# A change to a kernel

A Trainium2 kernel in raw Bass. Each change is traced through the code before it is run; then its result is given, and at the end why.

## The inputs

From the reference program:

~~~python
kernel_name = 'mk_decoder_postln_d1_seqx_r2_44c2c3'
~~~

The reference program's inputs, by name, type and shape:

~~~text
x: float32 [2, 1024, 512]
ctx_1024: float32 [2, 2048, 512]
L0_attn_Wq: float32 [512, 512]
L0_attn_bq: float32 [512]
L0_attn_Wk: float32 [512, 512]
L0_attn_bk: float32 [512]
L0_attn_Wv: float32 [512, 512]
L0_attn_bv: float32 [512]
L0_attn_Wo: float32 [512, 512]
L0_attn_bo: float32 [512]
L0_xattn_wq: float32 [512, 512]
L0_xattn_wk: float32 [512, 512]
L0_xattn_wv: float32 [512, 512]
L0_xattn_wo: float32 [512, 512]
L0_xattn_bo: float32 [512]
L0_ffn_router_w: float32 [512, 8]
L0_ffn_router_b: float32 [8]
L0_ffn_w1: float32 [8, 512, 1024]
L0_ffn_b1: float32 [8, 1024]
L0_ffn_w2: float32 [8, 1024, 512]
L0_ffn_b2: float32 [8, 512]
~~~

## The kernel

This version passes the check below. Parts that the changes do not touch are left out, as marked.

~~~python
import itertools
import numpy as np
from contextlib import ExitStack
import concourse.bass as bass
from concourse import mybir
F32 = mybir.dt.float32
F32R = mybir.dt.float32r
I32 = mybir.dt.int32
U32 = mybir.dt.uint32
ALU = mybir.AluOpType
ACT = mybir.ActivationFunctionType
AX = mybir.AxisListType
P = 128
B, T, M, D = 2, 1024, 2048, 512
H, DH = 16, 32
HG = P // DH
NG = H // HG
NC = D // P
# ... lines 19 to 23 left out
HT = NT // NH
# ... lines 25 to 37 left out
PASSES = 3
# ... lines 39 to 62 left out
        self.sem, self.value = sem, 0
class Signal:
    def __init__(self, on, by=1):
        self.on, self.sem, self.by, self.at = on, on.sem, by, {}
# ... lines 67 to 76 left out
    def wait_ge(self, sem, value):
        if self.seen.get(id(sem), 0) < value:
            self.seen[id(sem)] = value
            self.engine.wait_ge(sem, value)
class Steps:
    def __init__(self, engine, sem):
        self.engine, self.sem, self.value = engine, sem, 0
# ... lines 84 to 96 left out
def program(nc, t):
    ctx = ExitStack()
    with ctx:
# ... lines 100 to 169 left out
        before = put("before", [P, HT + 1, E])
# ... lines 171 to 178 left out
        w_parts = {"k": [put(f"wk_{p}", [P, NC, D], F32R) for p in ("hi", "lo")],
# ... lines 180 to 184 left out
        w_parts["q"] = [put(f"wq_{p}", [P, NC, D], F32R) for p in ("hi", "lo")]
# ... lines 186 to 189 left out
        w_parts["o"] = [put("wo_hi", [P, NC, D], F32R), Shelf(nc, wo_at)("wo_lo", [P, NC, D], F32R)]
# ... lines 191 to 203 left out
        kv, kv_part = put("kv", [P, NG, P + HG]), put("kv_part", [P, NG, P + 1])
# ... lines 205 to 212 left out
        w_raw = {"v": put("wv_raw", [P, NC, D]), "q": put("wq_raw", [P, NC, D]), "k": raw[1], "o": wo,
                 "ck": k_half, "cv": Shelf(nc, v_half_at)("xwv_raw", [P, NC, D])}
        w_parts["ck"], w_parts["cv"] = w_parts["k"], w_parts["v"]
        put = Shelf(nc, loop_base)
        w_parts["xq"] = [put("wxq_hi", [P, NC, D], F32R), Shelf(nc, wxq_at)("wxq_lo", [P, NC, D], F32R)]
# ... lines 218 to 249 left out
        stay_of = list(itertools.accumulate(int(i > 0 and turns[i - 1][0] != n) for i, (n, _) in enumerate(turns)))
# ... lines 251 to 268 left out
        w_in = {n: signal(f"w{n}_in", 16) for n in ("q", "o", "xq", "ck", "cv")}
# ... lines 270 to 275 left out
        chunk_lo, weight_lo = signals_on("sources_lo", 2)
        x_biased = signal("x_biased", HT)
        keys_summed, values_summed, queries_summed, kv_summed = signals_on("projections_summed", 4)
        keys_biased, keys_below, values_done, keys_done = signals_on("keys_values_done", 4)
        keys_exp, queries_above = signals_on("features_ready", 2)
# ... lines 281 to 321 left out
        b1_in = signal("b1_in", 16)
        tok_ready = signal("tok_ready")
        xg_in = signals("xg_in", NS, 16)
        xe_turned, xe_split_hi, xe_split = signal("xe_turned"), signal("xe_split_hi"), signal("xe_split")
        w1_split_hi, w2_split_hi = signals_on("experts_hi", 2)
        w1_split, w2_split = signals_on("experts_split", 2)
        up_summed, hid_done = signal("up_summed"), signal("hid_done")
        hid_split_hi, hid_split = signal("hid_split_hi"), signal("hid_split")
        down_summed, slot_out = signal("down_summed"), signal("slot_out", 16)
        eo_biased, eo_ready, slot_ready = signals_on("eo_done", 3)
        y_added = signal("y_added", 16)
        yf_in = signals("yf_in", PIECES_Y, 16)
        final_stats, final_root = signal("final_stats"), signal("final_root")
        final_act, final_dve = signal("final_act"), signal("final_dve")
        out_done = signals("out_done", 2, 16)
        dve_step, pool_step = (ctx.enter_context(nc.semaphore(n)) for n in ("dve_step", "pool_step"))
        signals_of = {
            "load_consts": lambda: (const_in, scratch_init),
            "load_bias": lambda n: (bias_in[n],),
            "load_first": lambda c: (x_first[c], wk_first[c]),
            "load_values": lambda c: (wv_first[c],),
            "load_weight": lambda n: (w_in[n],),
            "load_chunk": lambda m: (chunk_in[m % 2],),
            "fill_ones": lambda: (ones_set,),
            "store_ones": lambda: (ones_out,),
# ... lines 347 to 353 stand in the diff
            "mask_kv": lambda b: (kv_masked,),
            "heads": lambda b, n, p: (heads_summed, heads_scaled),
            "turn_heads": lambda b, n: (att_turned, att_t_hi, att_t_done),
            "project": lambda b, n: (projected, row_added),
            "norm1": lambda b, h: (x1_done,),
            "store_x1": lambda b, h: (x1_biased, x1_out[h]),
            "turn_x1": lambda b, h, k: (x1_turned, x1_t_hi, x1_t_done) if b else (x1_turned, x1_t_done),
            "x1_logits": lambda b, h: (x1_logits_summed, part_hi, part_out[part_slot["x1_logits", b, h]]),
            "xq": lambda b, h, g: (xq_summed, part_hi, part_lo, part_out[part_slot["xq", b, h, g]]),
            "ctx_k": lambda b, mc, u: (ctx_k_summed, part_hi, part_lo, part_out[part_slot["ctx_k", b, mc, u]]),
            "ctx_v": lambda b, mc, u: (ctx_v_summed, ctx_v_copied, v_out[u % 2]),
            "load_k": lambda stay, c, i: (k_in[stay % 2][c],),
            "load_q": lambda t, i: (q_in[t % PLACES],),
            "load_v": lambda stay, c: (v_in[c],),
            "one_rows": lambda i: (ones_in[i],),
            "load_fold": lambda: (fold_in,),
            "load_xwo": lambda: (xwo_in,),
            "zero_counts": lambda: (counts_zero,),
            "fold": lambda: (folds_summed, fold_copied, router_ready),
            "fold_turn": lambda: (folds_turned, folded),
            "max": lambda t, mc, k, j: (max_scored, max_taken),
            "shift_high": lambda t: (top_taken, top_hi),
            "shift_low": lambda t: (top_lo,),
            "shift": lambda t: (shift_turned, shift_copied),
            "load_shift": lambda t: (shift_in[t % PLACES],),
# ... lines 379 to 423 left out
        emptied_by = {
            "keys": keys_biased, "values": values_done, "queries": queries_above, "kv": kv_added,
            "heads": heads_scaled, "turn_heads": att_t_done, "project": row_added, "turn_x1": x1_t_done,
# ... lines 427 to 436 left out
        def do(stage, *key, ring=None):
            unit = (stage, *key)
            if ring is not None:
                take_bank(unit, ring.next())
            if stage in SHARED:
                s = len(part_slot) % 2
                part_slot[unit], part_before[unit], part_last[s] = s, part_last[s], unit
            plan.append(unit)
            for x in signals_of[stage](*key) if stage in signals_of else ():
                x.expect(unit if stage in SHARED and x in (part_hi, part_lo, *part_out) else key)
        def take_bank(unit, i):
            bank_of[unit], held_before[unit], holder[i] = i, holder.get(i), unit
# ... lines 449 to 451 left out
        class Ring:
            def __init__(self, *banks):
                self.banks, self.turn = banks, 0
            def next(self):
                self.turn += 1
                return self.banks[(self.turn - 1) % len(self.banks)]
        def emptied(unit):
            if unit[0] == "rows" and unit[-1] == LATE and unit[3] in BY_TENSOR:
                return x2_done[unit[1:-1]]
            return emptied_by[unit[0]][unit if unit[0] in SHARED else unit[1:]]
        def together(main, beside, beside_units, first, last):
            done = 0
            for i, _ in enumerate(main):
                while done < min(beside_units, beside_units * (i + 1 - first) // (last - first)):
                    next(beside, None)
                    done += 1
            for _ in beside:
                pass
        main_bank, side_bank = Ring(0, 1, 2, 3), Ring(4, 5, 6, 7)
        def load_chunk(m):
            if m < len(chunks):
                do("load_chunk", m)
        def split_chunk(m, c):
            if m < len(chunks):
                do("split_chunk", m, c)
        def fetch_x(b, h):
            if b < B:
                do("fetch_x", b, h)
        def linear_attention_sums(b):
# ... lines 481 to 494 stand in the diff
                    split_chunk(m + 1, n)
                    if m == 1:
                        do("split_weight", "o", n)
                    yield
                for g in range(NG):
                    do("queries", m, g, ring=main_bank)
                    yield
                    if g == 0:
                        for gg in range(NG):
                            do("kv", m, gg, ring=main_bank)
                        if h == NH - 1:
                            do("mask_kv", b)
                        if m == B * NH - 1:
                            do("load_weight", "ck")
                            do("load_weight", "cv")
                        yield
                    elif m == B * NH - 1 and g < NG - 1:
                        for c in range(NC):
                            do("split_weight", ("ck", "cv")[g - 1], c)
        SUM_UNITS = NH * (2 * HT + NG + 1)
        def attention_rows(b):
            def stage(n):
                if 2 <= n:
                    do("project", b, n - 2, ring=side_bank)
                if 1 <= n <= NT:
                    do("turn_heads", b, n - 1, ring=side_bank)
                if n < NT:
                    for pair in range(NG // 2):
                        do("heads", b, n, pair, ring=side_bank)
            def turn_x1(h, first):
                for k in (first, first + 1):
                    do("turn_x1", b, h, k, ring=side_bank)
# ... lines 527 to 535 left out
            stage(HT + 3)
            yield
            turn_x1(0, 2)
            do("store_x1", b, 0)
            fetch_x(b + 1, 0)
            stage(HT + 4)
            yield
            do("x1_logits", b, 0, ring=side_bank)
            do("xq", b, 0, 0, ring=side_bank)
            stage(HT + 5)
            yield
            do("norm1", b, 1)
            for g in range(1, NG):
                do("xq", b, 0, g, ring=side_bank)
                yield
            for k in (0, 2):
                turn_x1(1, k)
                yield
            do("store_x1", b, 1)
            fetch_x(b + 1, 1)
            do("x1_logits", b, 1, ring=side_bank)
            for g in range(NG):
                do("xq", b, 1, g, ring=side_bank)
                yield
        ROW_UNITS = NT + 2 + NG - 1 + 2 + NG
# ... lines 561 to 571 stand in the diff
                    i = main_bank.next()
                    take_bank(("ctx_v", b, mc, u), i)
# ... lines 574 to 580 stand in the diff
        MAX_UNITS = MCH * HT * HG
        max_bank = side_bank
        def maxima_of(t):
            for mc in range(MCH):
                for k in range(HT):
                    for j in range(HG):
                        do("max", t, mc, k, j, ring=max_bank)
                        if (mc, k, j) == (MCH - 1, HT - 1, HG - 1):
                            do("shift_high", t)
                        yield
        def shift_low(t):
            do("shift_low", t)
        def shift(t, ring):
            do("shift", t, ring=ring)
            do("load_shift", t)
        def load_k(stay, c):
            if stay < len(stays):
                for i in range(PARTS):
                    do("load_k", stay, c, i)
        def load_q(t):
            if t < len(turns):
                for i in range(PARTS + 1):
                    do("load_q", t, i)
        def load_v(stay, c):
            if stay < len(stays):
                do("load_v", stay, c)
        second_turn = maxima_of(1)
        def first_maxima():
            for i, _ in enumerate(maxima_of(0)):
# ... lines 610 to 615 stand in the diff
                if i == 4:
                    shift_low(0)
                if i == 12:
                    shift(0, side_bank)
                    for c in range(VQ):
                        load_v(0, c)
                yield
        def fetch_rows(b, h):
            yield WITHOUT_PE
            do("fetch_rows", b, h)
        def project_rows(b, h, part):
            for k in range(HT):
                yield WITH_PE
                do("rows", b, h, k, part, ring=next_s_bank)
        def fold_weights():
            yield WITH_PE
            do("fold", ring=next_s_bank)
            yield WITH_PE
            do("fold_turn", ring=next_s_bank)
        def begin_parts(b, h):
            take_bank(("parts", b, h), next_s_bank.next())
            do("parts_first", b, h)
        def rows_of(b, h):
            yield WITHOUT_PE
            do("fetch_parts", b, h)
            yield from project_rows(b, h, WHOLE)
            yield WITH_PE
            do("parts", b, h, ring=next_s_bank)
# ... lines 644 to 651 left out
            do("logits", b, h, ring=next_s_bank)
# ... lines 653 to 663 left out
            do("ranks", b, h, ring=next_s_bank)
# ... lines 665 to 672 left out
            do("table", b, h, ring=next_s_bank)
# ... lines 674 to 678 left out
        def start_side(generator):
            sides.append(generator)
            next_kind.append(next(generator))
        def side(*kinds):
            if not sides or next_kind[0] not in kinds:
                return False
            next_kind[0] = next(sides[0], None)
# ... lines 686 to 713 left out
        def denominators(until):
            pending.sort(key=lambda due: due[0])
            while pending and pending[0][0] <= until:
                _, t, s = pending.pop(0)
                if t not in den_begun:
                    take_bank(("den", t), DEN)
# ... lines 720 to 731 left out
        do("load_bias", "k")
        do("load_bias", "v")
        do("load_weight", "q")
        do("load_bias", "q")
        do("fill_ones")
        for c in range(NC):
            do("split_chunk", 0, c)
            do("split_weight", "k", c)
        for c in range(NC):
            do("split_weight", "v", c)
        load_chunk(1)
        do("load_weight", "o")
        do("load_bias", "o")
        do("load_weight", "xq")
        do("load_bias", "xo")
        do("store_ones")
        fetch_x(0, 0)
        fetch_x(0, 1)
        for _ in linear_attention_sums(0):
            pass
        together(linear_attention_sums(1), attention_rows(0), ROW_UNITS, 0, SUM_UNITS)
        together(context(0), attention_rows(1), ROW_UNITS, 0, CONTEXT_UNITS - 2 * NG)
        first_part = (*part_out, *v_out, *x1_out, ones_out, xq_summed, ctx_k_summed, ctx_v_summed, part_hi, part_lo,
                      ctx_v_copied, x_biased)
# ... lines 756 to 762 stand in the diff
        gates["loop"] = attention_end
        plan.append(("gate_loop", "loop"))
        context_end = [x.now() for x in (*part_out, *v_out, ctx_k_summed, ctx_v_summed, part_hi, part_lo, ctx_v_copied,
                                         max_taken, shift_copied)]
        key_loads, query_loads = [], []
        def loads_after_scores(t, s):
            stay = stay_of[t]
            if t == last_of[stay] and s % HT == HT - 1 and stay + 2 < len(stays):
                key_loads.extend((stay + 2, s // HT, i) for i in range(PARTS))
            for _ in range(1 if 0 < t < B * NG - 1 else PARTS):
                if key_loads:
                    do("load_k", *key_loads.pop(0))
            if s == MT - 1 and t + PLACES < len(turns):
                query_loads.extend((t + PLACES, i) for i in range(PARTS + 1))
            for _ in range(2):
                if query_loads:
                    do("load_q", *query_loads.pop(0))
        def second_stack():
            gates["second"] = context_end
            plan.append(("gate_second", "second"))
            do("one_rows", 1)
            query_loads.extend((2, i) for i in range(PARTS + 1))
            key_loads.extend((1, c, i) for c in range(MCH) for i in range(PARTS))
            do("zero_counts")
# ... lines 787 to 790 left out
        for s in range(2):
            for j in range(HG):
                do("score", 0, s, j, ring=next_score_bank)
# ... lines 794 to 802 left out
        def maxima(count):
            for _ in range(count):
                t, i = next(maxima_ahead, (None, None))
# ... lines 806 to 808 left out
        for turn, (n, h) in enumerate(turns):
            b, g = groups[n]
            stay = stay_of[turn]
            for s in range(0, MT, 2):
# ... lines 813 to 816 left out
                def scores(units):
                    for u in units:
                        if following[0] < len(turns):
                            do("score", following[0], following[1] + u // HG, u % HG, ring=next_score_bank)
# ... lines 821 to 832 left out
                if s == 0:
                    take_bank(("num", turn), NUM)
# ... lines 835 to 876 left out
        for k in range(HT):
            take_bank(("rows", b, h, k, LATE), next_s_bank.next())
# ... lines 879 to 899 left out
        do("logits", b, h, ring=next_s_bank)
# ... lines 901 to 904 left out
        do("ranks", b, h, ring=next_s_bank)
# ... lines 906 to 910 left out
        do("table", b, h, ring=next_s_bank)
# ... lines 912 to 919 left out
        def turn_xe(e, i):
            if e < E:
                do("turn_xe", e, i, ring=xe_ring)
# ... lines 923 to 930 left out
        take_bank(("up", 0, 0), up_ring.next())
# ... lines 932 to 934 left out
        take_bank(("up", 0, 1), up_ring.next())
# ... lines 936 to 942 left out
        for e in range(E):
# ... lines 944 to 950 left out
            for f in range(NF):
                do("up", e, f, ring=None if ("up", e, f) in bank_of else up_ring)
# ... lines 953 to 960 left out
            for i in range(NS):
                turn_xe(e + 1, i)
                gather(e + 2, i)
                do("down", e, i, ring=down_ring)
# ... lines 965 to 967 left out
        for i in range(NS):
# ... lines 969 to 976 left out
            do("finish", E - 1, i, ring=down_ring)
# ... lines 978 to 980 left out
        def three_passes(left, right):
            return [(a, b_) for c in range(NC) for a, b_ in ((left[0][:, c], right[0][:, c]),
                                                             (left[0][:, c], right[1][:, c]),
                                                             (left[1][:, c], right[0][:, c]))]
        def columns(parts, cols):
            return [part[:, :, cols] for part in parts]
        def chunk_columns(m, n):
            return columns(src_parts[m % 2], slice(n * P, (n + 1) * P))
# ... lines 989 to 999 left out
        def weight_free(name):
            last = B * NH - 1
            return {"ck": keys_summed, "cv": values_summed}[name][last, HT - 1]
# ... lines 1003 to 1013 left out
        def piece_y(q):
            first = q * TILES_Y % HALF_Y
            return yf_halves[q * TILES_Y // HALF_Y][:, first:first + TILES_Y, :]
        all_out_rows = t["out"].rearrange("b s d -> (b s) d")
        def out_rows(q):
            return all_out_rows[q * TILES_Y * P:(q + 1) * TILES_Y * P, :].rearrange("(n p) d -> p n d", p=P)
        def probs_before(t, s):
            earlier_step = t * MT + s - (13 if s % 2 else 5)
            return divmod(earlier_step, MT) if earlier_step >= 0 else None
        block = ctx.enter_context(nc.Block())
        @block.tensor
        def _(_eng):
            pe = Waits(nc.tensor)
            def free_bank(*unit):
                if held_before[unit]:
                    pe.wait_ge(*emptied(held_before[unit]))
                return bank(bank_of[unit])
            def accumulate(out, operands, start=True, stop=True):
                for n, (lhsT, rhs) in enumerate(operands):
                    done = nc.tensor.matmul(out, lhsT, rhs, start=start and n == 0,
                                            stop=stop and n == len(operands) - 1)
                return done
            def transpose_tile(out, row):
                for c in range(NC):
                    done = nc.tensor.transpose(out[:, tile_of(c)], row[:, tile_of(c)], identity[:, :])
# ... lines 1039 to 1053 stand in the diff
                for c in range(NC):
                    pe.wait_ge(*weight_lo["v", c])
                    done = accumulate(out, terms[c * PASSES:(c + 1) * PASSES], start=c == 0, stop=c == NC - 1)
                done.then_inc(values_summed.sem, 1)
            def queries(m, g):
                out = free_bank("queries", m, g)
                pe.wait_ge(*weight_lo["q", NC - 1])
                accumulate(out, three_passes(columns(w_parts["q"], tile_of(g)), src_parts[m % 2])) \
                    .then_inc(queries_summed.sem, 1)
            def kv_sums(m, g):
                out = free_bank("kv", m, g)
                pe.wait_ge(*keys_done[m, HT - 1])
                pe.wait_ge(*ones_set[()])
                accumulate(out[:, 0:P + 1], [(k_half[:, n, tile_of(g)], v_half[:, n, g, :]) for n in range(HT)]) \
                    .then_inc(kv_summed.sem, 1)
            def heads(b, n, pair):
                out = free_bank("heads", b, n, pair)
                pe.wait_ge(*kv_masked[b])
                pe.wait_ge(*queries_done[b * NH + n // HT, NG - 1])
                for k in range(2):
                    g = 2 * pair + k
                    done = accumulate(out[:, k * (P + HG):(k + 1) * (P + HG)], [(q_t[:, g, tile_of(n)], kv[:, g, :])])
                done.then_inc(heads_summed.sem, 1)
            def turn_heads(b, n):
                out = free_bank("turn_heads", b, n)
# ... lines 1079 to 1081 left out
            def project(b, n):
                out = free_bank("project", b, n)
                pe.wait_ge(*att_t_done[b, n])
                pe.wait_ge(*weight_lo["o", NC - 1])
                accumulate(out, three_passes(att_t, w_parts["o"])).then_inc(projected.sem, 1)
            def turn_x1(b, h, k):
                out = free_bank("turn_x1", b, h, k)
                pe.wait_ge(*x1_done[b, h])
                transpose_tile(out, x_nat[h][:, k, :]).then_inc(x1_turned.sem, 1)
            def xq(b, h, g):
                out = free_bank("xq", b, h, g)
                pe.wait_ge(*x1_t_done[b, h, HT - 1])
                if b:
                    pe.wait_ge(*weight_lo["xq", NC - 1])
                    accumulate(out, three_passes(columns(w_parts["xq"], tile_of(g)), x1_parts)) \
# ... lines 1097 to 1099 left out
                accumulate(out, [(wxq[:, c, tile_of(g)], x1_t[:, c, :]) for c in range(NC)]).then_inc(xq_summed.sem, 1)
# ... lines 1101 to 1104 left out
            def x1_logits(b, h):
                out = free_bank("x1_logits", b, h)
                pe.wait_ge(*x1_t_done[b, h, HT - 1])
                pe.wait_ge(*const_in[()])
                if b:
                    by_column_groups(out, [(router_pad[:, c, :], x1_parts[0][:, c, :].bitcast(F32)) for c in range(NC)],
                                     stop=False)
                    by_column_groups(out, [(router_pad[:, c, :], x1_parts[1][:, c, :].bitcast(F32)) for c in range(NC)],
                                     start=False).then_inc(x1_logits_summed.sem, 1)
                    return
                by_column_groups(out, [(router_pad[:, c, :], x1_t[:, c, :]) for c in range(NC)]) \
                    .then_inc(x1_logits_summed.sem, 1)
            def fold():
                out = free_bank("fold")
                pe.wait_ge(*fold_in[()])
                pe.wait_ge(*const_in[()])
                by_column_groups(out, [(router_pad[:, c, :], y_nat[:, c, :]) for c in range(NC)]) \
                    .then_inc(folds_summed.sem, 1)
            def fold_turn():
                out = free_bank("fold_turn")
                pe.wait_ge(*fold_copied[()])
                pe.wait_ge(*router_ready[()])
                for g in range(NG):
                    accumulate(out[:, g * E:(g + 1) * E], [(log_parts[:, tile_of(g)], selector[:, :])])
                accumulate(out[:, NG * E:(NG + 1) * E], [(ones[:, :], router_pad[:, c, 1:1 + E]) for c in range(NC)])
                accumulate(out[:, (NG + 1) * E:(NG + 2) * E], [(ones[:, :], router_scaled[:, c, :]) for c in range(NC)]) \
                    .then_inc(folds_turned.sem, 1)
            def ctx_k_terms(b, mc, u):
                return three_passes(columns(w_parts["k"], tile_of(u)), src_parts[chunk_of(b, mc) % 2])
# ... lines 1134 to 1140 stand in the diff
                terms = ctx_k_terms(b, mc, u)
                accumulate(bank(bank_of["ctx_k", b, mc, u]), terms[len(terms) // 2:], start=False) \
                    .then_inc(ctx_k_summed.sem, 1)
            def ctx_v_terms(b, mc, u):
# ... lines 1145 to 1150 stand in the diff
                terms = ctx_v_terms(b, mc, u)
                accumulate(bank(bank_of["ctx_v", b, mc, u]), terms[len(terms) // 2:], start=False) \
                    .then_inc(ctx_v_summed.sem, 1)
            def max_scores(t, mc, k, j):
                stay = stay_of[t]
                out = free_bank("max", t, mc, k, j)
                if j == 0 and k == 0:
                    pe.wait_ge(*k_in[stay % 2][mc][stay, mc, PARTS - 1])
                    pe.wait_ge(*q_in[t % PLACES][t, PARTS])
                    pe.wait_ge(*ones_in[stay % 2][stay % 2])
                nc.tensor.matmul(out, queries_of(t)[:, j, tile_of(k)],
                                 keys_of(t)[0:STK + SHIFT, j, mc * HALF:(mc + 1) * HALF], start=True, stop=True) \
                    .then_inc(max_scored.sem, 1)
            def shift(t):
                out = free_bank("shift", t)
                pe.wait_ge(*top_hi[t])
                pe.wait_ge(*top_lo[t])
                nc.tensor.matmul(out[0:SHIFT * HG * HT, 0:P], max_parts[:, t % 2].rearrange("p l j q -> p (l j q)"),
                                 identity[:, :], start=True, stop=True).then_inc(shift_turned.sem, 1)
            def score(t, s, j):
                stay = stay_of[t]
                out = free_bank("score", t, s, j)
                if j == 0:
                    pe.wait_ge(*k_in[stay % 2][s // HT][stay, s // HT, PARTS - 1])
# ... lines 1175 to 1179 left out
            def numerators(t, s):
# ... lines 1181 to 1184 left out
                if s == 0:
                    free_bank("num", t)
# ... lines 1187 to 1191 left out
            def denominators_of(t, s):
                begun = s == den_begun[t]
                if begun:
                    free_bank("den", t)
# ... lines 1196 to 1210 left out
            def rows_first(b, h, k):
                out = free_bank("rows", b, h, k, LATE)
                pe.wait_ge(*xo_added[b, h, k, EARLY])
                accumulate(out, [(identity[:, :], y_nat[:, k, :])], stop=False)
            def rows(b, h, k, part):
                unit = ("rows", b, h, k, part)
                begun = part == LATE and k in BY_TENSOR
                out = bank(bank_of[unit]) if begun else free_bank(*unit)
# ... lines 1219 to 1222 left out
                accumulate(out, [(heads_t[:, g, tile_of(h * HT + k)], xwo[:, g, :]) for g in gs], start=not begun) \
                    .then_inc(xo_summed.sem, 1)
            def parts_first(b, h):
                out = free_bank("parts", b, h)
                pe.wait_ge(*parts_in[b, h])
                accumulate(out, [(identity[:, :], log_parts[:, :])], stop=False)
            def parts(b, h):
                last = (b, h) == (B - 1, NH - 1)
                out = bank(bank_of["parts", b, h]) if last else free_bank("parts", b, h)
# ... lines 1232 to 1236 left out
            def logits(b, h):
                out = free_bank("logits", b, h)
                pe.wait_ge(*parts_copied[b, h])
                for k in range(HT):
                    done = accumulate(out[:, k * E:(k + 1) * E], [(log_parts[:, tile_of(k)], selector[:, :])])
                done.then_inc(logits_summed.sem, 1)
            def ranks(b, h):
                out = free_bank("ranks", b, h)
# ... lines 1245 to 1248 left out
                accumulate(out[:, 0:HT * E], [(earlier[:, :], ms[:, :, :].rearrange("p n e -> p (n e)"))], stop=False)
                if (b, h) == (B - 1, NH - 1):
                    for k in range(HT - 1):
                        accumulate(out[:, (k + 1) * E:HT * E],
                                   [(ones[:, :], ms[:, k:k + 1, :].to_broadcast([P, HT - 1 - k, E]))], start=False,
                                   stop=False)
                    accumulate(out[:, 0:HT * E], [(ones[:, :], before[:, 0:1, :].to_broadcast([P, HT, E]))],
# ... lines 1256 to 1258 left out
                accumulate(out[:, 0:HT * E], [(ones[:, :], before[:, 0:HT, :].rearrange("p n e -> p (n e)"))],
                           start=False).then_inc(ranks_summed.sem, 1)
            def table_sums(b, h):
                out = free_bank("table", b, h)
                for k in range(TOPK):
                    pe.wait_ge(*hot_ready[b, h, k])
                    done = accumulate(out[:, 0:2 * COLS],
# ... lines 1266 to 1268 left out
            def turn_xe(e, i):
                out = free_bank("turn_xe", e, i)
                pe.wait_ge(*xg_in[i][e, i])
                transpose_tile(out, xg[i]).then_inc(xe_turned.sem, 1)
            def up_products(e, f, halves):
                terms = [(w[:, c, tile_of(f)], x[:, c]) for c in range(NC)
                         for w, x in ((w1_hi, xe_hi), (w1_hi, xe_lo), (w1_lo, xe_hi))]
                both = pairs[bank_of["up", e, f] // 2]
                for n, (w, x) in enumerate(terms):
                    for h in halves:
                        done = nc.tensor.matmul(both[:, h, 0:HC], w, x[:, h * HC:(h + 1) * HC],
                                                start=n == 0, stop=n == len(terms) - 1)
                return done
            def up_first(e, f):
                free_bank("up", e, f)
                pe.wait_ge(*w1_split[e, NC - 1])
                pe.wait_ge(*xe_split[e, HC // P])
                up_products(e, f, (0,))
            def up(e, f):
                begun = e == 0 and f < 2
                if not begun:
                    free_bank("up", e, f)
                if f == 0:
                    pe.wait_ge(*w1_split[e, NC - 1])
                    pe.wait_ge(*xe_split[e, NS - 1])
                up_products(e, f, (1,) if begun else (0, 1)).then_inc(up_summed.sem, 1)
            def finish(e, i):
                down_products(e, i, free_bank("finish", e, i))
            def down(e, i):
                down_products(e, i, free_bank("down", e, i))
            def down_products(e, i, out):
                if i == 0:
                    pe.wait_ge(*w2_split[e, NF - 2])
                for f in range(NF):
                    pe.wait_ge(*hid_split[e, f])
                    done = accumulate(out, [(a[:, f, tile_of(i)], w[:, f, :])
# ... lines 1305 to 1311 stand in the diff
                    "rows_first": rows_first, "rows": rows, "parts_first": parts_first, "parts": parts,
                    "x1_logits": x1_logits, "fold": fold, "fold_turn": fold_turn, "logits": logits, "ranks": ranks,
                    "table": table_sums, "turn_xe": turn_xe,
                    "up_first": up_first, "up": up, "down": down, "finish": finish}
            for stage, *key in plan:
                if stage in here:
                    here[stage](*key)
        @block.vector
        def _(_eng):
            dve, V = Waits(nc.vector), nc.vector
            step = Steps(dve, dve_step)
            def pass_gate(name):
                for at in gates[name]:
                    dve.wait_ge(*at)
            def fill_ones():
                V.memset(one_tile[:, :, :].bitcast(F32), 1.0)
                step.settle(V.memset(zero_tile[:, :, :].bitcast(F32), 0.0))
                V.memset(v_half[:, :, :, P:P + 1], 1.0).then_inc(ones_set.sem, 1)
            def split_chunk(m, c):
                dve.wait_ge(*chunk_hi[m, c])
                hi, lo = src_parts[m % 2]
                V.tensor_tensor(lo[:, c, :], raw[m % 2][:, c, :], hi[:, c, :].bitcast(F32), ALU.subtract) \
                    .then_inc(chunk_lo.sem, 1)
            def split_weight(name, c):
                dve.wait_ge(*weight_hi[name, c])
                if name == "xq":
                    dve.wait_ge(*xq_summed[0, NH - 1, NG - 1])
                hi, lo = w_parts[name]
                V.tensor_tensor(lo[:, c, :], w_raw[name][:, c, :], hi[:, c, :].bitcast(F32), ALU.subtract) \
                    .then_inc(weight_lo.sem, 1)
            def keys(m, n):
                s = n % 2
                dve.wait_ge(*bias_in["k"]["k"])
                if m or n >= 2:
                    dve.wait_ge(*keys_done[(m, n - 2) if n >= 2 else (m - 1, HT - 2 + n)])
                dve.wait_ge(*keys_summed[m, n])
                V.tensor_tensor(pre[s][:, :], bank(bank_of["keys", m, n]), bias_rows["k"][:, :], ALU.add) \
                    .then_inc(keys_biased.sem, 1)
                dve.wait_ge(*keys_biased[m, n])
                V.tensor_scalar(low[s][:, :], pre[s][:, :], 0.0, None, ALU.min).then_inc(keys_below.sem, 1)
            def values(m, n):
# ... lines 1353 to 1357 left out
                V.tensor_tensor(v_half[:, n, :, 0:P], bank(bank_of["values", m, n]).rearrange("p (g e) -> p g e", g=NG),
                                bias_rows["v"][:, :].rearrange("p (g e) -> p g e", g=NG), ALU.add) \
                    .then_inc(values_done.sem, 1)
                dve.wait_ge(*keys_exp[m, n])
                V.scalar_tensor_tensor(k_half[:, n, :], pre[s][:, :], 0.0, low[s][:, :], ALU.max, ALU.add) \
                    .then_inc(keys_done.sem, 1)
            def queries(m, g):
# ... lines 1365 to 1368 left out
                V.tensor_scalar(low[s][:, :], bank(bank_of["queries", m, g]), bq_col[:, g:g + 1], 0.0,
# ... lines 1370 to 1373 left out
                dve.wait_ge(*weight_lo["q", NC - 1])
                V.tensor_tensor(q_t[:, g, h * HALF:(h + 1) * HALF], pre[s][:, :], low[s][:, :], ALU.add) \
                    .then_inc(queries_done.sem, 1)
            def kv_sums(m, g):
                got = bank(bank_of["kv", m, g])[:, 0:P + 1]
# ... lines 1379 to 1383 left out
            def mask_kv(b):
# ... lines 1385 to 1388 left out
                for g in range(NG):
                    V.tensor_tensor(kv[:, g, 0:P], kv_part[:, g, 0:P], same_head[:, :], ALU.mult)
                    done = V.tensor_scalar(kv[:, g, P:P + HG], head_of[:, :], kv_part[:, g, P:P + 1], None, ALU.mult)
                done.then_inc(kv_masked.sem, 1)
            def heads(b, n, pair):
                both = bank(bank_of["heads", b, n, pair])[:, 0:2 * (P + HG)].rearrange("p (k w) -> p k w", k=2)
# ... lines 1395 to 1697 left out
            here = {"gate_loop": pass_gate, "gate_second": pass_gate, "gate_experts": pass_gate, "gate_tail": pass_gate,
                    "fill_ones": fill_ones, "split_chunk": split_chunk, "split_weight": split_weight, "keys": keys,
                    "values": values, "queries": queries, "kv": kv_sums, "mask_kv": mask_kv, "heads": heads,
# ... lines 1701 to 1708 left out
            for stage, *key in plan:
                if stage in here:
                    here[stage](*key)
        @block.scalar
        def _(_eng):
# ... lines 1714 to 1717 left out
            def split_chunk(m, c):
                act.wait_ge(*chunk_landed(m, c))
                if m >= 2:
                    act.wait_ge(*summed_last(m - 2))
                S.activation(src_parts[m % 2][0][:, c, :], raw[m % 2][:, c, :], ACT.Copy).then_inc(chunk_hi.sem, 1)
            def split_weight(name, c):
                act.wait_ge(*weight_landed(name, c))
                if name in ("ck", "cv"):
# ... lines 1726 to 1728 left out
                S.activation(w_parts[name][0][:, c, :], w_raw[name][:, c, :], ACT.Copy).then_inc(weight_hi.sem, 1)
            def keys(m, n):
                s = n % 2
                act.wait_ge(*keys_below[m, n])
                S.activation(low[s][:, :], low[s][:, :], ACT.Exp).then_inc(keys_exp.sem, 1)
            def queries(m, g):
# ... lines 1735 to 1738 left out
                S.activation(pre[s][:, :], bank(bank_of["queries", m, g]), ACT.Relu, bias=bq_col[:, g:g + 1]) \
# ... lines 1740 to 1874 left out
            here = {"gate_loop": pass_gate, "gate_second": pass_gate, "gate_experts": pass_gate, "gate_tail": pass_gate,
                    "split_chunk": split_chunk, "split_weight": split_weight, "keys": keys, "queries": queries,
# ... lines 1877 to 1881 left out
            for stage, *key in plan:
                if stage in here:
                    here[stage](*key)
            act.wait_ge(*out_done[0].now())
        @block.gpsimd
        def _(_eng):
# ... lines 1888 to 1987 left out
            here = {"gate_loop": pass_gate, "gate_second": pass_gate, "gate_experts": pass_gate, "gate_tail": pass_gate,
# ... lines 1989 to 1992 left out
            for stage, *key in plan:
                if stage in here:
                    here[stage](*key)
            pool.wait_ge(*slot_out.now())
        @block.sync
        def _(_eng):
# ... lines 1999 to 2014 left out
            def load_weight(name):
                src, tile = {"q": ("wq_t", w_raw["q"]), "o": ("wo_t", wo),
                             "xq": ("xwq_t", wxq), "ck": ("xwk_t", w_raw["ck"]), "cv": ("xwv_t", w_raw["cv"])}[name]
                if name in ("ck", "cv"):
                    sp.wait_ge(*kv_summed[B * NH - 1, NG - 1])
                Q.dma_start(tile[:, :, :], t[src].rearrange("(c p) n -> p c n", p=P)).then_inc(w_in[name].sem, 16)
            def load_chunk(m):
                if m == 1:
                    sp.wait_ge(*weight_lo["k", NC - 1])
                else:
                    sp.wait_ge(*chunk_lo[m - 2, NC - 1])
                Q.dma_start(raw[m % 2][:, :, :], chunks[m].rearrange("(c p) n -> p c n", p=P)) \
                    .then_inc(chunk_in[m % 2].sem, 16)
# ... lines 2028 to 2032 left out
            def fetch_x(b, h):
# ... lines 2034 to 2036 left out
                else:
                    sp.wait_ge(*weight_lo["q" if h else "v", NC - 1])
# ... lines 2039 to 2073 left out
            def load_q(t, i):
                n, h = turns[t]
                b, g = groups[n]
                landed = q_in[t % PLACES].sem
                if t >= PLACES:
                    sp.wait_ge(*scored[t - PLACES, MT - 1, HG - 1])
                if i < PARTS:
                    part = q_parts[b, g, int(i == 2), :, h * HALF:(h + 1) * HALF].rearrange("(j r) m -> r j m", r=DH)
                    Q.dma_start(queries_of(t, slice(i * DH, (i + 1) * DH)).bitcast(F32), part).then_inc(landed, 16)
                else:
                    Q.dma_start(queries_of(t, slice(STK, STK + SHIFT)).bitcast(F32),
                                zero_row_parts.rearrange("r (j m) -> r j m", j=HG)).then_inc(landed, 16)
# ... lines 2086 to 2159 left out
            here = {"gate": pass_gate, "gate_second": pass_gate, "gate_sp": pass_gate, "gate_tail": pass_gate,
                    "load_first": load_first, "load_values": load_values, "load_bias": load_bias, "load_weight": load_weight,
                    "load_chunk": load_chunk, "store_ones": store_ones, "fetch_x": fetch_x, "store_x1": store_x1, "xq": xq,
                    "ctx_k": ctx_k, "ctx_v": ctx_v, "load_k": load_k, "load_q": load_q, "load_v": load_v,
# ... lines 2164 to 2167 left out
            for stage, *key in plan:
                if stage in here:
                    here[stage](*key)
# ... lines 2171 to 2212 left out
~~~

## The check

Each version is built for the chip and then run in the instruction-level simulator with its race detector on. The run must end, and the outputs must be finite and agree with the reference within bounds. A version can fail by a data race, a semaphore race, a deadlock, NaN or inf, wrong values, a read of memory that it has not written, or a refusal by the build. The simulator fills memory that was never written with NaN and refuses most reads of bytes that still belong to an earlier tile.

## Change 1, to the kernel above

~~~diff
--- before.py
+++ after.py
@@ -347,7 +347,8 @@
             "split_chunk": lambda m, c: (chunk_hi, chunk_lo),
             "split_weight": lambda n, c: (weight_hi, weight_lo),
             "fetch_x": lambda b, h: (x_in[h], x_biased),
-            "keys": lambda m, n: (keys_summed, keys_biased, keys_below, keys_exp),
+            "first_keys": lambda m, n: (keys_summed,),
+            "keys": lambda m, n: (*([keys_summed] if m else []), keys_biased, keys_below, keys_exp),
             "values": lambda m, n: (values_summed, values_done, keys_done),
             "queries": lambda m, g: (queries_summed, queries_below, queries_above, queries_done),
             "kv": lambda m, g: (kv_summed, kv_added),
@@ -481,14 +482,18 @@
             for h in range(NH):
                 m = b * NH + h
                 load_chunk(m + 2)
+                if m == 0:
+                    for n in range(HT):
+                        take_bank(("keys", 0, n), main_bank.next())
+                        do("first_keys", 0, n)
                 for n in range(HT):
                     if m or n != 1:
-                        do("keys", m, n, ring=main_bank)
+                        do("keys", m, n, ring=main_bank if m else None)
                         yield
                     if (m, n) == (0, 0):
-                        do("keys", 0, 1, ring=main_bank)
+                        do("keys", 0, 1)
                         yield
-                    do("values", m, n, ring=main_bank)
+                    do("values", m, n, ring=main_bank if m else side_bank)
                     if m == 0 and n == 1:
                         for c in range(NC):
                             do("split_weight", "q", c)
@@ -561,11 +566,11 @@
         def context(b):
             for mc in range(MCH):
                 m = chunk_of(b, mc)
-                load_chunk(m + 2)
                 for u in range(NG):
                     i = main_bank.next()
                     take_bank(("ctx_k", b, mc, u), i)
                     do("ctx_k_first", b, mc, u)
+                    split_chunk(m + 1, u)
                     yield
                     do("ctx_k", b, mc, u)
                     yield
@@ -574,7 +579,8 @@
                     do("ctx_v_first", b, mc, u)
                     yield
                     do("ctx_v", b, mc, u)
-                    split_chunk(m + 1, u)
+                    if u == 1:
+                        load_chunk(m + 2)
                     yield
         CONTEXT_UNITS = MCH * 4 * NG
         next_score_bank, next_s_bank = Ring(0, 1, 2), Ring(3, 4, 5)
@@ -610,6 +616,8 @@
                 if i % (HT * HG) == HG:
                     if i // (HT * HG) + 1 < MCH:
                         load_k(0, 1 + i // (HT * HG))
+                if i == HT * HG + HT * HG // 2:
+                    load_q(1)
                 yield
             for i in range(MAXIMA_AHEAD):
                 next(second_turn)
@@ -756,7 +764,6 @@
         gate("loads", *first_part)
         load_q(0)
         load_k(0, 0)
-        load_q(1)
         do("one_rows", 0)
         attention_end = [x.now() for x in first_part]
         together(context(1), first_maxima(), MAX_UNITS + MAXIMA_AHEAD + 1, 3 * NG, CONTEXT_UNITS - 2)
@@ -1039,15 +1046,23 @@
                 return done
             def keys(m, n):
                 terms = three_passes(chunk_columns(m, n), w_parts["k"])
+                if m == 0:
+                    return
                 out = free_bank("keys", m, n)
+                pe.wait_ge(*chunk_lo[m, NC - 1])
+                accumulate(out, terms).then_inc(keys_summed.sem, 1)
+            def first_keys(m, n):
+                if n:
+                    return
+                outs = [free_bank("keys", m, k) for k in range(HT)]
                 for c in range(NC):
-                    if m == 0:
-                        pe.wait_ge(*chunk_lo[m, c])
-                        pe.wait_ge(*weight_lo["k", c])
-                    else:
-                        pe.wait_ge(*chunk_lo[m, NC - 1])
-                    done = accumulate(out, terms[c * PASSES:(c + 1) * PASSES], start=c == 0, stop=c == NC - 1)
-                done.then_inc(keys_summed.sem, 1)
+                    pe.wait_ge(*chunk_lo[m, c])
+                    pe.wait_ge(*weight_lo["k", c])
+                    for k in range(HT):
+                        terms = three_passes(chunk_columns(m, k), w_parts["k"])
+                        done = accumulate(outs[k], terms[c * PASSES:(c + 1) * PASSES], start=c == 0, stop=c == NC - 1)
+                        if c == NC - 1:
+                            done.then_inc(keys_summed.sem, 1)
             def values(m, n):
                 out = free_bank("values", m, n)
                 terms = three_passes(chunk_columns(m, n), w_parts["v"])
@@ -1134,7 +1149,7 @@
             def ctx_k_first(b, mc, u):
                 out = free_bank("ctx_k", b, mc, u)
                 pe.wait_ge(*chunk_lo[chunk_of(b, mc), NC - 1])
-                pe.wait_ge(*weight_lo["cv", NC - 1])
+                pe.wait_ge(*weight_lo["ck", NC - 1])
                 terms = ctx_k_terms(b, mc, u)
                 accumulate(out, terms[:len(terms) // 2], stop=False)
             def ctx_k(b, mc, u):
@@ -1145,6 +1160,7 @@
                 return three_passes(chunk_columns(chunk_of(b, mc), u), w_parts["v"])
             def ctx_v_first(b, mc, u):
                 out = free_bank("ctx_v", b, mc, u)
+                pe.wait_ge(*weight_lo["cv", NC - 1])
                 terms = ctx_v_terms(b, mc, u)
                 accumulate(out, terms[:len(terms) // 2], stop=False)
             def ctx_v(b, mc, u):
@@ -1305,7 +1321,7 @@
                                             for a, w in ((hid_hi, w2_hi), (hid_hi, w2_lo), (hid_lo, w2_hi))],
                                       start=f == 0, stop=f == NF - 1)
                 done.then_inc(down_summed.sem, 1)
-            here = {"keys": keys, "values": values, "queries": queries, "kv": kv_sums, "heads": heads,
+            here = {"first_keys": first_keys, "keys": keys, "values": values, "queries": queries, "kv": kv_sums, "heads": heads,
                     "turn_heads": turn_heads, "project": project, "turn_x1": turn_x1, "xq": xq,
                     "ctx_k_first": ctx_k_first, "ctx_k": ctx_k, "ctx_v_first": ctx_v_first, "ctx_v": ctx_v,
                     "max": max_scores, "shift": shift, "score": score, "num": numerators, "den": denominators_of,
~~~

### Trace

1. The hunks, in the diff's order.
- `signals_of`: `first_keys` takes `keys_summed`; `keys` expects it only for m > 0.
- `linear_attention_sums`: for m = 0 four banks are taken at once from `main_bank`, `keys` takes no ring, and `values` takes `side_bank`.
- `context`: `split_chunk(m + 1, u)` moves up behind `ctx_k_first`; `load_chunk(m + 2)` moves down behind `ctx_v`, at u == 1. Touches `raw`, `src_parts`, `chunk_in`.
- `first_maxima`: `load_q(1)` at i = HT*HG + HT*HG//2; the earlier `load_q(1)` is removed.
- Tensor engine: `first_keys` accumulates four key tiles, c outermost; `keys` returns for m = 0; `ctx_k_first` waits for "ck", `ctx_v_first` for "cv"; `here` gains `first_keys`.

2. Sizes. T = 1024 and P = 128 give 8 tiles. NH = 2 halves is consistent with `HALF` column use and `HT = NT // NH` = 4. NC = NG = 4. With M = 2048 and HALF = 512, MCH = 4. Projections use chunks 0..3; context uses 4..11, taking `chunk_of` as consecutive (its definition is left out).

3. Signal numbering. `projections_summed` is shared by keys, values, queries and kv. The plan now expects keys (0,0)..(0,3) as 1..4, then values (0,0) as 5. Are the increments in that order? The tensor engine runs `first_keys(0, 0)`, which issues `.then_inc(keys_summed.sem, 1)` for k = 0, 1, 2, 3 at c = 3; trips n = 1..3 return at `if n:`, and `keys` returns at `if m == 0:`. That is four increments for four expectations. The Trainium skill states that matmuls start and complete in program order, so value k + 1 means tile k is complete. Values then bring 5 and up. For m = 1 the lambda includes `keys_summed` again and `keys` increments once. The count closes.

4. Vector engine with the new numbers. Its order is keys 0, keys 1, values 0, values 1, then the "q" split, keys 2 and so on. It waits for 1, 2, 5, 6, and for keys (0,2) it needs 3, already seen as 6. `Waits` skips it correctly, because 6 implies 3 on one monotone semaphore. `keys_biased`, `keys_below`, `keys_exp`, `values_done` and `keys_done` are still expected in the unchanged do-order of keys and values.

5. Banks. Keys (0,0..3) hold 0, 1, 2, 3; `free_bank` meets no earlier holder. Are four open groups a problem? `has_written` clearing covers one 2 KiB bank per the PSUM page of the Trainium skill, and each group has its own bank. Each group gets start at c = 0, stop at c = 3, and 12 terms in the same order as before. `bank_of` for k = 1..3 is needed in the first trip; the whole plan is made before the `Block`, so the entries exist.

6. Values (0,0..3) take 4, 5, 6, 7, all fresh. Main ring position after the m = 0 keys and values is 4, where it was 8: both 0 modulo 4. Queries (0,0) takes bank 0, whose holder is now keys (0,0), and `emptied` gives `keys_biased[0, 0]`. That is increment-on-completion of the vector read. Side ring position is 4, again 0 modulo 4; the first side unit of `attention_rows(0)` takes bank 4 with holder values (0,0), emptied by `values_done`. Previously main-ring users waited on values; now side users do. Closed.

7. Could `first_keys` deadlock? It needs `chunk_lo[0, c]` and `weight_lo["k", c]`, both from splits placed before it in the plan. The sync queue stops at `fetch_x(0, 1)` on `weight_lo["q", 3]`, whose split follows values (0,1) on the vector engine. The shown parts of values need chunk 0 and the "v" weights, loaded ahead of that fetch; weight "q" is also loaded ahead. `load_chunk(1)` precedes the fetch too and waits only for "k". `load_chunk(2)`, behind it, is not needed by `first_keys`. No cycle.

8. First context trip, m = 4. Chunk 5 was loaded by `load_chunk(3 + 2)` in the projections. After `ctx_k_first(0,0,0)` the splits of chunk 5 go into `src_parts[1]`. Can they overwrite data still being read? The scalar engine waits for `summed_last(3)`, whose definition is left out; the final use of chunk 3 is queries (3,3), ahead in the tensor queue. The lo write waits for `chunk_hi[5, c]`, so it inherits that order.

9. Middle trip, m = 5: splits of chunk 6 write `src_parts[0]`, last read by ctx_v (0,0,3). That matmul stands before `ctx_k_first(0,1,0)` in the plan, so a wait for it is satisfiable. Chunk 6 was issued behind `ctx_v` of m = 4 at u = 1. That load waits for `chunk_lo[4, NC - 1]`; the lo split follows the hi split, so both readers of `raw[0]` have finished. Is the load now after its own split? No: splits of 6 come behind `ctx_k_first` in m = 5, after the load in m = 4.

10. Boundary and last trips. At m = 7 chunk 9 is loaded and chunk 8 split. At m = 8 the splits of 9 find it loaded. At m = 9 chunk 11 is loaded, at m = 10 split; at m = 10 and 11 the load guard stops 12 and 13, and at m = 11 the split guard stops 12. Each same-parity `chunk_in` increment is issued only after the previous chunk's lo splits, hence after the landing wait of that chunk. No ambiguous semaphore wait appears.

11. The weaker weight wait. Does `ctx_k_first` read anything of "cv"? Its terms use `w_parts["k"]`, filled by "ck"; `weight_lo["ck", 3]` implies all four hi and lo parts. For chunk 4, `chunk_lo[4, 3]` is waited separately. `ctx_v_first` reads `w_parts["v"]` and now waits for `weight_lo["cv", 3]` before its first matmul. `ctx_v` follows in the same queue. Both splits come in m = 3, g = 1 and 2, before context. Closed with the protection intact.

12. `load_q(1)`. i = 24 occurs once in the 64 trips. It is after the "loads" gate, so the DRAM parts and the destination had already been cleared for it. The first reader is `max_scores(1, 0, 0, 0)` through `next(second_turn)` after all 64 trips, which waits for `q_in[1][1, PARTS]`. The expectation is recorded before that reader. Is turn 1 subject to a recycling wait? Turn 2 is loaded in `second_stack` and later turns as t + PLACES from t = 0, which fits PLACES = 3, so no. Delaying it on the sync queue adds only waits for units earlier in the plan. The number of yields is unchanged, so `together` keeps its pacing.

13. The address overlays are partly left out. `load_q(1)` uses a place that was already live across context(1), and the chunk buffers are live there too; the moves extend neither past its old end. The gates snapshot `first_part` at the same plan point.

14. No fault is found. The riskiest access is the earlier split of chunk m + 1 into `src_parts`, held by `act.wait_ge(*summed_last(m - 2))`; next is the reuse of banks 0..3, held by `keys_biased`. All moved waits point to earlier plan units. The forecast is a pass, with the left-out `summed_last` as the main residue.

Verdict before the run: it passes the check (chance of passing: 88 in 100).

### Result

The version passed the check. It also gave the right result on a Trainium2 chip.

## Why change 1 passed

A near version deadlocked:

~~~text
DeadlockException: Deadlock detected!
simulate(): machine quiescent with 51 timeline(s) still parked — deadlock:
  core 0 I-11351: parked on SemWait { wait: SyncWait { sync_type: semaphore, id: 139, ant_name: Some("keys_values_done"), wait_mode: sem_ge_imm, wait_value: Some(10), wait_reg: None }, receive_overhead_ns: 11 }
  core 0 I-16012: parked on SemWait { wait: SyncWait { sync_type: semaphore, id: 139, ant_name: Some("keys_values_done"), wait_mode: sem_ge_imm, wait_value: Some(6), wait_reg: None }, receive_overhead_ns: 8 }
[cut]
~~~

From that version to this one:

~~~diff
--- before.py
+++ after.py
@@ -348,5 +348,6 @@
             "split_weight": lambda n, c: (weight_hi, weight_lo),
             "fetch_x": lambda b, h: (x_in[h], x_biased),
-            "keys": lambda m, n: (keys_summed, keys_biased, keys_below, keys_exp),
+            "first_keys": lambda m, n: (keys_summed,),
+            "keys": lambda m, n: (*([keys_summed] if m else []), keys_biased, keys_below, keys_exp),
             "values": lambda m, n: (values_summed, values_done, keys_done),
             "queries": lambda m, g: (queries_summed, queries_below, queries_above, queries_done),
@@ -484,9 +485,12 @@
                 if m == 0:
                     for n in range(HT):
-                        do("keys", m, n, ring=main_bank)
+                        take_bank(("keys", 0, n), main_bank.next())
+                        do("first_keys", 0, n)
+                for n in range(HT):
+                    if m or n != 1:
+                        do("keys", m, n, ring=main_bank if m else None)
                         yield
-                for n in range(HT):
-                    if m:
-                        do("keys", m, n, ring=main_bank)
+                    if (m, n) == (0, 0):
+                        do("keys", 0, 1)
                         yield
                     do("values", m, n, ring=main_bank if m else side_bank)
@@ -1043,4 +1047,6 @@
             def keys(m, n):
                 terms = three_passes(chunk_columns(m, n), w_parts["k"])
+                if m == 0:
+                    return
                 out = free_bank("keys", m, n)
                 pe.wait_ge(*chunk_lo[m, NC - 1])
@@ -1316,6 +1322,5 @@
                                       start=f == 0, stop=f == NF - 1)
                 done.then_inc(down_summed.sem, 1)
-            here = {"keys": lambda m, n: keys(m, n) if m else first_keys(m, n),
-                    "values": values, "queries": queries, "kv": kv_sums, "heads": heads,
+            here = {"first_keys": first_keys, "keys": keys, "values": values, "queries": queries, "kv": kv_sums, "heads": heads,
                     "turn_heads": turn_heads, "project": project, "turn_x1": turn_x1, "xq": xq,
                     "ctx_k_first": ctx_k_first, "ctx_k": ctx_k, "ctx_v_first": ctx_v_first, "ctx_v": ctx_v,
~~~

The easiest place to break was the vector engine's order of keys and values for m = 0. Its `keys` waits at n >= 2 for `keys_done[m, n - 2]`, since `pre` and `low` have two places. `keys_done` is incremented by `values`, later on the same engine.

The near version did all four `keys` units before any `values`. The four then expect `keys_biased` and `keys_below` as 1 to 8 on `keys_values_done`, and values (0,0) as 9 and 10. Keys (0,2) waits for 10, which only a later instruction of its own queue could raise. That matches the parked wait for 10. The parked wait for 6 is likely the scalar engine's `keys_below[0, 2]`. The message gives the values but does not name the units.

Here `first_keys` carries only the matmuls ahead. `if m or n != 1:` and `do("keys", 0, 1)` keep the vector order keys 0, keys 1, values 0, values 1, keys 2. So `keys_done[0, 0]` is 6 and `keys_done[0, 1]` is 8, both raised before keys 2 and keys 3 need them. The deciding rule comes from the code: a wait must not depend on a later instruction of the same in-order queue. The Trainium skill (TensorE page) adds that matmuls complete in order, which keeps `keys_summed` 1 to 4 sound.

The trace in hindsight. Steps 3 and 4 decided it: four increments for four expectations, and the vector order keys 0, keys 1, values 0, values 1, keys 2. The main gap is in step 4, which closed `keys_done` as "unchanged do-order" without tracing the vector wait for `keys_done[m, n - 2]`, the one that hung the near version. Step 14 ranked the chunk splits and the bank reuse as riskiest instead. Steps 8, 13 and 14 leaned on `summed_last` and buffer addresses that are left out, step 2 on constants and `chunk_of`; the simulator found no race there, and the chip's right result is separate evidence for its own run.

To carry over. When matmuls are hoisted ahead of their consumers, recheck the order of the consumers' plan units on their own engine: with two scratch places, keys n must still come after the values n - 2 that frees its place.
